# A change to a kernel

A Trainium2 kernel in Tile for eight cores. Each change is traced through the code before it is run; then its result is given, and at the end why.

## The inputs

From the reference program:

~~~python
kernel_name = 'mk_adj_preln_d1_adj_r2_1c4a02'
_drawn_inputs = setup_float32
def setup_float32(seed: int=0):
    np.random.seed(seed)
    _w = jnp.asarray
    def _rec_inputs():
        import jax
        import jax.numpy as jnp
        _gk = jax.random.key(0)
        x = 7.22e-05 + 1 * jax.random.normal(jax.random.fold_in(_gk, 1), (16, 512, 512), jnp.float32)
        _a = jax.random.bernoulli(jax.random.fold_in(_gk, 2), 0.03125, (16, 512, 512))
        _a = jnp.logical_or(_a, jnp.swapaxes(_a, -1, -2))
        _a = jnp.logical_or(_a, jnp.eye(512, dtype=bool))
        _af = _a.astype(jnp.float32)
        _af = _af * jax.random.uniform(jax.random.fold_in(_gk, 3), (16, 512, 512), jnp.float32, 0.05, 4.42607)
        adj = _af
        return (x, adj)
    x, adj = _rec_inputs()
    def _L0_gnn_setup():
        import jax, jax.numpy as jnp
        import numpy as np
        NUM_HEADS = 16
        key = jax.random.key(0)
        ks = jax.random.split(key, 7)
        B, N, D = (16, 256, 512)
        return {'x': jax.random.normal(ks[0], (B, N, D), dtype=jnp.float32), 'spatial_encoding': jax.random.normal(ks[1], (B, N, N), dtype=jnp.float32), 'edge_encoding': jax.random.normal(ks[2], (B, N, N), dtype=jnp.float32), 'Wq': jax.random.normal(ks[3], (D, D), dtype=jnp.float32) * D ** (-0.5), 'Wk': jax.random.normal(ks[4], (D, D), dtype=jnp.float32) * D ** (-0.5), 'Wv': jax.random.normal(ks[5], (D, D), dtype=jnp.float32) * D ** (-0.5), 'Wo': jax.random.normal(ks[6], (D, D), dtype=jnp.float32) * D ** (-0.5)}
    _L0_gnn_all = _L0_gnn_setup()
    _L0_gnn_in = {k: v for k, v in _L0_gnn_all.items() if k in ('Wq', 'Wk', 'Wv', 'Wo')}
    del _L0_gnn_all
    return {'x': x, 'adj': adj, 'L0_gnn_Wq': _L0_gnn_in['Wq'], 'L0_gnn_Wk': _L0_gnn_in['Wk'], 'L0_gnn_Wv': _L0_gnn_in['Wv'], 'L0_gnn_Wo': _L0_gnn_in['Wo']}
def setup_float32(seed=0):
    import zlib
    import numpy as np
    out = dict(_drawn_inputs(seed))
    spreads = {}
    factors = {'L0_gnn_Wq': 3.249, 'L0_gnn_Wk': 3.203}
    for name, (base, spread) in spreads.items():
        noise = np.random.default_rng([zlib.crc32(name.encode()), seed]).standard_normal(out[name].shape)
        drawn = base * np.exp(spread * noise) if base else spread * noise
        out[name] = jnp.asarray(drawn.astype(out[name].dtype))
    for name, factor in factors.items():
        out[name] = (out[name] * factor).astype(out[name].dtype)
    return out
def setup_inputs():
    return {k: jnp.asarray(v).astype(jnp.bfloat16) for k, v in setup_float32(0).items()}
~~~

## The kernel

This version passes the check below.

~~~python
import concourse.bass as bass
import concourse.mybir as mybir
import concourse.tile as tile
from concourse.libnrt import (
    PhysicalAddress,
    get_dma_mask_from_physical,
    logical_to_physical_core_id,
)
BF = mybir.dt.bfloat16
F32 = mybir.dt.float32
AF = mybir.ActivationFunctionType
ALU = mybir.AluOpType
ENG = mybir.EngineType
NB = 2
N = 512
D = 512
T = 4
G = 4
HPG = 4
HD = 32
SCALE = float(D) ** -0.5
EPS = 1e-5
def input_shard_spec():
    ax = ("core_a", "core_b", "hbm")
    return {"x": (ax, None, None), "adj": (ax, None, None)}
def kernel(tc, ins, outs):
    nc = tc.nc
    out = outs[0]
    x, adj = ins["x"], ins["adj"]
    wins = {k: ins["L0_gnn_W" + k] for k in "qkvo"}
    with (
        tc.sbuf_pool(name="const", bufs=1) as cp,
        tc.sbuf_pool(name="work", bufs=2) as wp,
        tc.psum_pool(name="ps", bufs=3) as ps,
    ):
        ident = cp.tile([128, 128], BF, name="ident")
        nc.gpsimd.memset(ident[:], 1.0)
        nc.gpsimd.affine_select(
            out=ident[:], in_=ident[:], compare_op=ALU.is_equal, fill=0.0,
            base=0, pattern=[[-1, 128]], channel_multiplier=1,
        )
        epst = cp.tile([128, 1], F32, name="epst")
        nc.gpsimd.memset(epst[:], EPS)
        chunks = [(0, 0, 4), (1, 0, 2), (1, 2, 2)]
        recv = [cp.tile([128, 7, L * D], BF, name=f"recv{i}") for i, (_, _, L) in enumerate(chunks)]
        xs = [cp.tile([128, T, D], BF, name=f"xs{b}") for b in range(NB)]
        an = [cp.tile([128, T, N], BF, name=f"an{b}") for b in range(NB)]
        wn = {k: cp.tile([128, 4, D], BF, name=f"wn_{k}", tag="wn", bufs=3) for k in "qkvo"}
        wt = {k: cp.tile([128, 4, D], BF, name=f"wt_{k}") for k in "qkvo"}
        def load_x(b, ts, eng):
            eng.dma_start(
                out=xs[b][:, ts, :], in_=x[b].rearrange("(p t) d -> p t d", t=T)[:, ts, :]
            )
        def load_w(k, cs, eng):
            eng.dma_start(
                out=wn[k][:, cs, :], in_=wins[k].rearrange("(c p) d -> p c d", p=128)[:, cs, :]
            )
        def load_adj(b, eng):
            eng.dma_start(out=an[b][:], in_=adj[b].rearrange("(p t) m -> p t m", t=T))
        load_x(0, slice(0, 1), nc.sync)
        load_x(0, slice(1, 2), nc.scalar)
        load_x(0, slice(2, 3), nc.sync)
        load_x(0, slice(3, 4), nc.scalar)
        load_w("q", slice(0, 1), nc.sync)
        load_w("k", slice(0, 1), nc.scalar)
        load_adj(0, nc.sync)
        load_w("q", slice(1, 4), nc.sync)
        load_w("k", slice(1, 4), nc.sync)
        load_w("v", slice(0, 4), nc.sync)
        load_x(1, slice(0, 4), nc.sync)
        load_adj(1, nc.sync)
        load_w("o", slice(0, 4), nc.sync)
        va = [cp.tile([128, T, 16, HD + 1], BF, name=f"va{b}") for b in range(NB)]
        for b in range(NB):
            nc.gpsimd.memset(va[b][:, :, :, HD:HD + 1], 1.0)
        hT = [cp.tile([128, 4, N], BF, name=f"hT{b}", tag="hy", bufs=3) for b in range(NB)]
        ET = [cp.tile([128, T, N], BF, name=f"ET{b}") for b in range(NB)]
        qT = [[cp.tile([128, N], BF, name=f"qT{b}{g}") for g in range(G)] for b in range(NB)]
        kT = [[cp.tile([128, N], BF, name=f"kT{b}{g}") for g in range(G)] for b in range(NB)]
        osb = [cp.tile([128, T, D], BF, name=f"osb{b}") for b in range(NB)]
        oT = [[cp.tile([128, N], BF, name=f"oT{b}{g}") for g in range(G)] for b in range(NB)]
        ysb = [cp.tile([128, T, D], BF, name=f"y{b}", tag="hy", bufs=3) for b in range(NB)]
        def m_tile(dt=F32):
            return ps.tile([128, 2048 // mybir.dt.size(dt)], dt, name="m", tag="m", bufs=2)
        def transpose_n(srcs):
            pt = m_tile(BF)
            for i, s in enumerate(srcs):
                nc.tensor.transpose(pt[:, i * 128:(i + 1) * 128], s, ident[:])
            n = len(srcs)
            return pt[:, :n * 128].rearrange("p (a b) -> p a b", a=n)
        def evac(dst, src, on_act):
            with tc.high_priority():
                if on_act:
                    nc.scalar.copy(dst, src)
                else:
                    nc.vector.tensor_copy(dst, src)
        def w_t(k, eb, on_act=True):
            pt = transpose_n([wn[k][:, eb, dk * 128:(dk + 1) * 128] for dk in range(4)])
            evac(wt[k][:, :, eb * 128:(eb + 1) * 128], pt, on_act)
        xh = [None, None]
        def layernorm(b):
            xh[b] = wp.tile([128, T, D], BF, name="xh", tag="xh", bufs=1)
            st = wp.tile([128, T, 6], F32, name="st")
            mv = wp.tile([128, T, 2], F32, name="mv")
            ln = wp.tile([128, T], F32, name="ln")
            rs = wp.tile([128, T], F32, name="rs")
            for t in range(T):
                nc.vector.bn_stats(st[:, t, :], xs[b][:, t, :])
            for t in range(T):
                nc.vector.bn_aggr(mv[:, t, :], st[:, t, :])
            nc.scalar.activation(ln[:], mv[:, :, 1], AF.Ln, bias=epst[:])
            nc.scalar.activation(rs[:], ln[:], AF.Exp, scale=-0.5)
            for t in range(T):
                nc.vector.tensor_scalar(
                    xh[b][:, t, :], xs[b][:, t, :], mv[:, t, 0:1], rs[:, t:t + 1],
                    ALU.subtract, ALU.mult,
                )
        def h_t(b, t):
            pt = transpose_n([xh[b][:, t, dk * 128:(dk + 1) * 128] for dk in range(4)])
            with tc.high_priority():
                nc.vector.tensor_scalar(hT[b][:, :, t * 128:(t + 1) * 128], pt, 0.0, None, ALU.max)
        def adj_t(b, t):
            cols = an[b][:].rearrange("p t (q u) -> p t u q", u=T)
            pt = transpose_n([cols[:, tt, t, :] for tt in range(T)])
            with tc.high_priority():
                nc.scalar.activation(
                    ET[b][:, t, :].rearrange("p (a c) -> p a c", a=4), pt, AF.Exp, scale=2.0
                )
        def qk(k, b, g):
            dst = (qT if k == "q" else kT)[b][g]
            pm = m_tile()
            for dk in range(4):
                nc.tensor.matmul(
                    pm[:], lhsT=wt[k][:, dk, g * 128:(g + 1) * 128], rhs=hT[b][:, dk, :],
                    start=dk == 0, stop=dk == 3,
                )
            with tc.high_priority():
                if k == "q":
                    nc.vector.tensor_scalar(dst[:], pm[:], SCALE, None, ALU.mult)
                else:
                    nc.vector.tensor_copy(dst[:], pm[:])
        def v_proj(b, t):
            pm = m_tile()
            for dk in range(4):
                nc.tensor.matmul(
                    pm[:], lhsT=hT[b][:, dk, t * 128:(t + 1) * 128], rhs=wt["v"][:, dk, :],
                    start=dk == 0, stop=dk == 3,
                )
            evac(va[b][:, t, :, :HD], pm[:].rearrange("p (h d) -> p h d", d=HD), True)
        Ps = {}
        def visit(b, g, t0, L, u):
            W = 128 * L
            per = 512 // W
            P = wp.tile([128, HPG, per, W], BF, name="P", tag="P", bufs=10)
            Ps[b, g, t0, u] = P
            S = [ps.tile([128, 2, 512], F32, name="S", tag="S", bufs=3) for _ in range(2)]
            with tc.high_priority():
                for i in range(per):
                    mt = u * per + i
                    for h4 in range(HPG):
                        r = slice(h4 * HD, (h4 + 1) * HD)
                        nc.tensor.matmul(
                            S[h4 // 2][:, h4 % 2, i * W:(i + 1) * W],
                            lhsT=kT[b][g][r, mt * 128:(mt + 1) * 128],
                            rhs=qT[b][g][r, t0 * 128:t0 * 128 + W],
                            start=True, stop=True, tile_position=(h4 * HD, 0),
                        )
                for pair in range(2):
                    nc.scalar.activation(
                        P[:, 2 * pair:2 * pair + 2, :, :],
                        S[pair][:].rearrange("p j (i w) -> p j i w", w=W), AF.Exp,
                    )
        def bias(b, g, t0, L, u):
            W = 128 * L
            per = 512 // W
            P = Ps[b, g, t0, u]
            e = ET[b][:, u * per:(u + 1) * per, t0 * 128:t0 * 128 + W]
            nc.vector.tensor_tensor(
                P[:], P[:], e.unsqueeze(1).to_broadcast([128, HPG, per, W]), ALU.mult
            )
        def pv(b, g, t0, L, pair):
            per = 4 // L
            om = m_tile()
            ov = om[:, :L * 2 * (HD + 1)].rearrange("p (l j c) -> p l j c", l=L, j=2)
            for l in range(L):
                for j in range(2):
                    h4 = pair * 2 + j
                    for mt in range(T):
                        nc.tensor.matmul(
                            ov[:, l, j, :],
                            lhsT=Ps[b, g, t0, mt // per][:, h4, mt % per, l * 128:(l + 1) * 128],
                            rhs=va[b][:, mt, g * HPG + h4, :],
                            start=mt == 0, stop=mt == T - 1,
                        )
            rec = wp.tile([128, L, 2, 1], F32, name="rec", tag="rec", bufs=4)
            h0 = (g * HPG + pair * 2) * HD
            with tc.high_priority():
                nc.vector.reciprocal(rec[:], ov[:, :, :, HD:HD + 1])
                nc.vector.tensor_tensor(
                    osb[b][:, t0:t0 + L, h0:h0 + 2 * HD].rearrange("p l (j c) -> p l j c", j=2),
                    ov[:, :, :, :HD], rec[:].to_broadcast([128, L, 2, HD]), ALU.mult,
                )
        def o_t(b, g, t0, L):
            pt = transpose_n([osb[b][:, t0 + l, g * 128:(g + 1) * 128] for l in range(L)])
            with tc.high_priority():
                nc.vector.tensor_copy(
                    oT[b][g][:, t0 * 128:(t0 + L) * 128].rearrange("p (a c) -> p a c", a=L), pt
                )
        def out_proj(b, t):
            pm = m_tile()
            for g in range(G):
                nc.tensor.matmul(
                    pm[:], lhsT=oT[b][g][:, t * 128:(t + 1) * 128], rhs=wt["o"][:, g, :],
                    start=g == 0, stop=g == G - 1,
                )
            with tc.high_priority():
                nc.vector.tensor_tensor(ysb[b][:, t, :], pm[:], xs[b][:, t, :], ALU.add)
        with tc.collective(
            replica_groups=[list(range(8))], shared_outs=[r[:] for r in recv], sems=len(chunks)
        ) as cc:
            def exchange(ci):
                b, t0, L = chunks[ci]
                mine = ysb[b][:, t0:t0 + L, :].rearrange("p t d -> p (t d)")
                for arm in tc.SwitchCoreId([ENG.Pool, ENG.SP], n=128):
                    lead = arm.logical - arm.logical % 8
                    root = logical_to_physical_core_id(lead, arm.node_id_4)
                    if arm.logical == lead:
                        total = 0
                        for r in range(1, 8):
                            other = logical_to_physical_core_id(lead + r, arm.node_id_4)
                            total += bin(get_dma_mask_from_physical(other, root)).count("1")
                        rows = out.rearrange("(r b) (p t) d -> r b p t d", b=NB, t=T)
                        nc.sync.dma_start(
                            out=rows[0, b, :, t0:t0 + L, :], in_=ysb[b][:, t0:t0 + L, :]
                        )
                        if ci == 0:
                            cc.wait_entry_barrier(synchronizes=[])
                        cc.wait_inc(cc.sems[ci], total, acquire=[recv[ci][:]])
                        for r in range(1, 8):
                            nc.sync.dma_start(
                                out=rows[r, b, :, t0:t0 + L, :],
                                in_=recv[ci][:, r - 1, :].rearrange("p (t d) -> p t d", t=L),
                            )
                    else:
                        pa = PhysicalAddress.from_phys(root, node_id=arm.node_id_4)
                        cc.remote_dma(
                            recv[ci][:, arm.logical - lead - 1, :], mine,
                            remote_sem=cc.sems[ci], pid=pa.pnc, routing_id=pa.rid,
                            dma_engine_mask=get_dma_mask_from_physical(int(arm) % 128, root),
                        )
            fill = {
                0: [("at", 0, 0), ("at", 0, 1), ("wt", "q", 1), ("wt", "k", 1)],
                1: [("at", 0, 2), ("at", 0, 3), ("q", 0, 1)],
                2: [("k", 0, 1), ("wt", "v", 0), ("wt", "v", 1)],
                3: [("wt", "v", 2), ("wt", "v", 3), ("v", 0, 0)],
                4: [("v", 0, 1), ("wt", "q", 2), ("wt", "k", 2)],
                5: [("v", 0, 2), ("v", 0, 3)],
                6: [("pv", 0, 0, 0, 4, 0), ("q", 0, 2)],
                7: [("pv", 0, 0, 0, 4, 1), ("k", 0, 2), ("ot", 0, 0, 0, 4)],
                8: [("wt", "q", 3), ("wt", "k", 3), ("ln", 1)],
                9: [("pv", 0, 1, 0, 4, 0), ("q", 0, 3)],
                10: [("pv", 0, 1, 0, 4, 1), ("k", 0, 3), ("ot", 0, 1, 0, 4)],
                11: [("ht", 1, 0), ("ht", 1, 1), ("at", 1, 0), ("at", 1, 1)],
                12: [("ht", 1, 2), ("ht", 1, 3), ("at", 1, 2), ("at", 1, 3)],
                13: [("pv", 0, 2, 0, 4, 0), ("pv", 0, 2, 0, 4, 1)],
                14: [("q", 1, 0), ("wt", "o", 0), ("wt", "o", 1), ("ot", 0, 2, 0, 4)],
                15: [("k", 1, 0), ("wt", "o", 2), ("wt", "o", 3)],
                16: [("q", 1, 1), ("v", 1, 0)],
                17: [("k", 1, 1), ("pv", 0, 3, 0, 4, 0)],
                18: [("q", 1, 2), ("pv", 0, 3, 0, 4, 1)],
                19: [("k", 1, 2), ("ot", 0, 3, 0, 4), ("v", 1, 1)],
                20: [("q", 1, 3), ("v", 1, 2)],
                21: [("k", 1, 3), ("v", 1, 3)],
                22: [("op", 0, 0), ("pv", 1, 0, 0, 2, 0), ("pv", 1, 0, 0, 2, 1)],
                23: [("op", 0, 1), ("op", 0, 2), ("ot", 1, 0, 0, 2)],
                24: [("op", 0, 3), ("ex", 0), ("pv", 1, 1, 0, 2, 0), ("pv", 1, 1, 0, 2, 1)],
                25: [("pv", 1, 2, 0, 2, 0), ("pv", 1, 2, 0, 2, 1), ("ot", 1, 1, 0, 2)],
                26: [("pv", 1, 3, 0, 2, 0), ("pv", 1, 3, 0, 2, 1), ("ot", 1, 2, 0, 2)],
                27: [("ot", 1, 3, 0, 2), ("op", 1, 0)],
                28: [("op", 1, 1), ("ex", 1), ("pv", 1, 0, 2, 2, 0), ("pv", 1, 0, 2, 2, 1)],
                29: [("ot", 1, 0, 2, 2)],
                30: [("pv", 1, 1, 2, 2, 0), ("pv", 1, 1, 2, 2, 1)],
                31: [("ot", 1, 1, 2, 2)],
                32: [("pv", 1, 2, 2, 2, 0), ("pv", 1, 2, 2, 2, 1),
                     ("ot", 1, 2, 2, 2), ("pv", 1, 3, 2, 2, 0), ("pv", 1, 3, 2, 2, 1),
                     ("ot", 1, 3, 2, 2), ("op", 1, 2), ("op", 1, 3), ("ex", 2)],
            }
            ops = {
                "wt": w_t, "at": adj_t, "ht": h_t, "v": v_proj, "pv": pv, "ot": o_t,
                "op": out_proj, "ex": exchange, "ln": layernorm,
                "q": lambda b, g: qk("q", b, g), "k": lambda b, g: qk("k", b, g),
            }
            visits = [(0, g, 0, 4, u) for g in range(G) for u in range(4)]
            visits += [(1, g, t0, 2, u) for t0 in (0, 2) for g in range(G) for u in range(2)]
            with tc.manual_schedule(engines={ENG.PE}):
                warm = m_tile()
                for _ in range(40):
                    nc.tensor.matmul(warm[:, :128], lhsT=ident[:], rhs=ident[:], start=True, stop=True)
                w_t("q", 0)
                w_t("k", 0)
                layernorm(0)
                for t in range(T):
                    h_t(0, t)
                qk("q", 0, 0)
                qk("k", 0, 0)
                for i, v in enumerate(visits):
                    visit(*v)
                    for f in fill[i]:
                        ops[f[0]](*f[1:])
                    bias(*v)
                for f in fill[32]:
                    ops[f[0]](*f[1:])
~~~

## The check

Each version is built for the chip and then run in the instruction-level simulator with its race detector on. The run must end, and the outputs must be finite and agree with the reference within bounds. A version can fail by a data race, a semaphore race, a deadlock, NaN or inf, wrong values, a read of memory that it has not written, or a refusal by the build. The simulator fills memory that was never written with NaN and refuses most reads of bytes that still belong to an earlier tile. Tile gives a tile its slot at its first write; tiles of one tag take their slots in the order in which the code first writes them, while other ready work may be reordered; a deadlock over slots is found when the kernel is built.

## Change 1, to the kernel above

~~~diff
--- before.py
+++ after.py
@@ -39,9 +39,9 @@
             out=ident[:], in_=ident[:], compare_op=ALU.is_equal, fill=0.0,
             base=0, pattern=[[-1, 128]], channel_multiplier=1,
         )
-        epst = cp.tile([128, 1], F32, name="epst")
-        nc.gpsimd.memset(epst[:], EPS)
-        chunks = [(0, 0, 4), (1, 0, 2), (1, 2, 2)]
+        epsn = cp.tile([128, 1], F32, name="epsn")
+        nc.gpsimd.memset(epsn[:], -0.5)
+        chunks = [(0, 0, 4), (1, 0, 2), (1, 2, 1), (1, 3, 1)]
         recv = [cp.tile([128, 7, L * D], BF, name=f"recv{i}") for i, (_, _, L) in enumerate(chunks)]
         xs = [cp.tile([128, T, D], BF, name=f"xs{b}") for b in range(NB)]
         an = [cp.tile([128, T, N], BF, name=f"an{b}") for b in range(NB)]
@@ -94,7 +94,7 @@
                     nc.scalar.copy(dst, src)
                 else:
                     nc.vector.tensor_copy(dst, src)
-        def w_t(k, eb, on_act=True):
+        def w_t(k, eb, on_act=False):
             pt = transpose_n([wn[k][:, eb, dk * 128:(dk + 1) * 128] for dk in range(4)])
             evac(wt[k][:, :, eb * 128:(eb + 1) * 128], pt, on_act)
         xh = [None, None]
@@ -102,14 +102,17 @@
             xh[b] = wp.tile([128, T, D], BF, name="xh", tag="xh", bufs=1)
             st = wp.tile([128, T, 6], F32, name="st")
             mv = wp.tile([128, T, 2], F32, name="mv")
-            ln = wp.tile([128, T], F32, name="ln")
+            ve = wp.tile([128, T], F32, name="ve")
             rs = wp.tile([128, T], F32, name="rs")
             for t in range(T):
                 nc.vector.bn_stats(st[:, t, :], xs[b][:, t, :])
-            for t in range(T):
                 nc.vector.bn_aggr(mv[:, t, :], st[:, t, :])
-            nc.scalar.activation(ln[:], mv[:, :, 1], AF.Ln, bias=epst[:])
-            nc.scalar.activation(rs[:], ln[:], AF.Exp, scale=-0.5)
+                if t % 2 == 1:
+                    h = slice(t - 1, t + 1)
+                    nc.vector.tensor_scalar(ve[:, h], mv[:, h, 1], EPS, None, ALU.add)
+                    nc.gpsimd.tensor_tensor(
+                        rs[:, h], ve[:, h], epsn[:].to_broadcast([128, 2]), ALU.pow
+                    )
             for t in range(T):
                 nc.vector.tensor_scalar(
                     xh[b][:, t, :], xs[b][:, t, :], mv[:, t, 0:1], rs[:, t:t + 1],
@@ -136,9 +139,9 @@
                 )
             with tc.high_priority():
                 if k == "q":
-                    nc.vector.tensor_scalar(dst[:], pm[:], SCALE, None, ALU.mult)
+                    nc.scalar.mul(dst[:], pm[:], SCALE)
                 else:
-                    nc.vector.tensor_copy(dst[:], pm[:])
+                    nc.scalar.copy(dst[:], pm[:])
         def v_proj(b, t):
             pm = m_tile()
             for dk in range(4):
@@ -147,58 +150,67 @@
                     start=dk == 0, stop=dk == 3,
                 )
             evac(va[b][:, t, :, :HD], pm[:].rearrange("p (h d) -> p h d", d=HD), True)
-        Ps = {}
-        def visit(b, g, t0, L, u):
-            W = 128 * L
-            per = 512 // W
-            P = wp.tile([128, HPG, per, W], BF, name="P", tag="P", bufs=10)
-            Ps[b, g, t0, u] = P
-            S = [ps.tile([128, 2, 512], F32, name="S", tag="S", bufs=3) for _ in range(2)]
-            with tc.high_priority():
-                for i in range(per):
-                    mt = u * per + i
-                    for h4 in range(HPG):
+        NV = 32
+        RING = 9
+        ring = cp.tile([128, 4 * RING, 512], BF, name="ring")
+        visits = [(0, g, 0, 4, u) for g in range(G) for u in range(4)]
+        visits += [(1, g, t0, L, u) for t0, L in ((0, 2), (2, 1), (3, 1)) for g in range(G)
+                   for u in range(L)]
+        slot = {}
+        for i, v in enumerate(visits):
+            slot[v] = (i % RING) * 4
+        def triple(k):
+            S = ps.tile([128, 3, 512], F32, name="S", tag="S", bufs=2)
+            units = range(3 * k, min(3 * k + 3, 4 * NV))
+            with tc.high_priority():
+                for i in range(4):
+                    for n, un in enumerate(units):
+                        b, g, t0, L, u = visits[un // 4]
+                        h4, W = un % 4, 128 * L
+                        per = 512 // W
+                        if i >= per:
+                            continue
+                        mt = u * per + i
                         r = slice(h4 * HD, (h4 + 1) * HD)
                         nc.tensor.matmul(
-                            S[h4 // 2][:, h4 % 2, i * W:(i + 1) * W],
+                            S[:, n, i * W:(i + 1) * W],
                             lhsT=kT[b][g][r, mt * 128:(mt + 1) * 128],
                             rhs=qT[b][g][r, t0 * 128:t0 * 128 + W],
                             start=True, stop=True, tile_position=(h4 * HD, 0),
                         )
-                for pair in range(2):
-                    nc.scalar.activation(
-                        P[:, 2 * pair:2 * pair + 2, :, :],
-                        S[pair][:].rearrange("p j (i w) -> p j i w", w=W), AF.Exp,
-                    )
+                s0, n = (3 * k) % (4 * RING), len(units)
+                nc.scalar.activation(ring[:, s0:s0 + n, :], S[:, :n, :], AF.Exp)
         def bias(b, g, t0, L, u):
             W = 128 * L
             per = 512 // W
-            P = Ps[b, g, t0, u]
+            s0 = slot[b, g, t0, L, u]
+            P = ring[:, s0:s0 + 4, :].rearrange("p h (i w) -> p h i w", w=W)
             e = ET[b][:, u * per:(u + 1) * per, t0 * 128:t0 * 128 + W]
             nc.vector.tensor_tensor(
-                P[:], P[:], e.unsqueeze(1).to_broadcast([128, HPG, per, W]), ALU.mult
+                P, P, e.unsqueeze(1).to_broadcast([128, HPG, per, W]), ALU.mult
             )
-        def pv(b, g, t0, L, pair):
+        def pv(b, g, t0, L, h0, nh):
             per = 4 // L
             om = m_tile()
-            ov = om[:, :L * 2 * (HD + 1)].rearrange("p (l j c) -> p l j c", l=L, j=2)
+            ov = om[:, :L * nh * (HD + 1)].rearrange("p (l j c) -> p l j c", l=L, j=nh)
             for l in range(L):
-                for j in range(2):
-                    h4 = pair * 2 + j
+                for j in range(nh):
                     for mt in range(T):
+                        s0 = slot[b, g, t0, L, mt // per] + h0 + j
+                        w0 = (mt % per) * 128 * L + l * 128
                         nc.tensor.matmul(
                             ov[:, l, j, :],
-                            lhsT=Ps[b, g, t0, mt // per][:, h4, mt % per, l * 128:(l + 1) * 128],
-                            rhs=va[b][:, mt, g * HPG + h4, :],
+                            lhsT=ring[:, s0, w0:w0 + 128],
+                            rhs=va[b][:, mt, g * HPG + h0 + j, :],
                             start=mt == 0, stop=mt == T - 1,
                         )
-            rec = wp.tile([128, L, 2, 1], F32, name="rec", tag="rec", bufs=4)
-            h0 = (g * HPG + pair * 2) * HD
+            rec = wp.tile([128, L, nh, 1], F32, name="rec", tag="rec", bufs=4)
+            c0 = (g * HPG + h0) * HD
             with tc.high_priority():
                 nc.vector.reciprocal(rec[:], ov[:, :, :, HD:HD + 1])
                 nc.vector.tensor_tensor(
-                    osb[b][:, t0:t0 + L, h0:h0 + 2 * HD].rearrange("p l (j c) -> p l j c", j=2),
-                    ov[:, :, :, :HD], rec[:].to_broadcast([128, L, 2, HD]), ALU.mult,
+                    osb[b][:, t0:t0 + L, c0:c0 + nh * HD].rearrange("p l (j c) -> p l j c", j=nh),
+                    ov[:, :, :, :HD], rec[:].to_broadcast([128, L, nh, HD]), ALU.mult,
                 )
         def o_t(b, g, t0, L):
             pt = transpose_n([osb[b][:, t0 + l, g * 128:(g + 1) * 128] for l in range(L)])
@@ -254,44 +266,42 @@
                 2: [("k", 0, 1), ("wt", "v", 0), ("wt", "v", 1)],
                 3: [("wt", "v", 2), ("wt", "v", 3), ("v", 0, 0)],
                 4: [("v", 0, 1), ("wt", "q", 2), ("wt", "k", 2)],
-                5: [("v", 0, 2), ("v", 0, 3)],
-                6: [("pv", 0, 0, 0, 4, 0), ("q", 0, 2)],
-                7: [("pv", 0, 0, 0, 4, 1), ("k", 0, 2), ("ot", 0, 0, 0, 4)],
-                8: [("wt", "q", 3), ("wt", "k", 3), ("ln", 1)],
-                9: [("pv", 0, 1, 0, 4, 0), ("q", 0, 3)],
-                10: [("pv", 0, 1, 0, 4, 1), ("k", 0, 3), ("ot", 0, 1, 0, 4)],
-                11: [("ht", 1, 0), ("ht", 1, 1), ("at", 1, 0), ("at", 1, 1)],
+                5: [("q", 0, 2), ("v", 0, 2)],
+                6: [("k", 0, 2), ("v", 0, 3)],
+                7: [("pv", 0, 0, 0, 4, 0, 2), ("pv", 0, 0, 0, 4, 2, 2)],
+                8: [("wt", "q", 3), ("wt", "k", 3), ("ln", 1), ("ot", 0, 0, 0, 4)],
+                9: [("pv", 0, 1, 0, 4, 0, 2), ("q", 0, 3)],
+                10: [("pv", 0, 1, 0, 4, 2, 2), ("k", 0, 3)],
+                11: [("ht", 1, 0), ("ht", 1, 1), ("at", 1, 0), ("at", 1, 1), ("ot", 0, 1, 0, 4)],
                 12: [("ht", 1, 2), ("ht", 1, 3), ("at", 1, 2), ("at", 1, 3)],
-                13: [("pv", 0, 2, 0, 4, 0), ("pv", 0, 2, 0, 4, 1)],
-                14: [("q", 1, 0), ("wt", "o", 0), ("wt", "o", 1), ("ot", 0, 2, 0, 4)],
-                15: [("k", 1, 0), ("wt", "o", 2), ("wt", "o", 3)],
-                16: [("q", 1, 1), ("v", 1, 0)],
-                17: [("k", 1, 1), ("pv", 0, 3, 0, 4, 0)],
-                18: [("q", 1, 2), ("pv", 0, 3, 0, 4, 1)],
-                19: [("k", 1, 2), ("ot", 0, 3, 0, 4), ("v", 1, 1)],
-                20: [("q", 1, 3), ("v", 1, 2)],
-                21: [("k", 1, 3), ("v", 1, 3)],
-                22: [("op", 0, 0), ("pv", 1, 0, 0, 2, 0), ("pv", 1, 0, 0, 2, 1)],
-                23: [("op", 0, 1), ("op", 0, 2), ("ot", 1, 0, 0, 2)],
-                24: [("op", 0, 3), ("ex", 0), ("pv", 1, 1, 0, 2, 0), ("pv", 1, 1, 0, 2, 1)],
-                25: [("pv", 1, 2, 0, 2, 0), ("pv", 1, 2, 0, 2, 1), ("ot", 1, 1, 0, 2)],
-                26: [("pv", 1, 3, 0, 2, 0), ("pv", 1, 3, 0, 2, 1), ("ot", 1, 2, 0, 2)],
-                27: [("ot", 1, 3, 0, 2), ("op", 1, 0)],
-                28: [("op", 1, 1), ("ex", 1), ("pv", 1, 0, 2, 2, 0), ("pv", 1, 0, 2, 2, 1)],
-                29: [("ot", 1, 0, 2, 2)],
-                30: [("pv", 1, 1, 2, 2, 0), ("pv", 1, 1, 2, 2, 1)],
-                31: [("ot", 1, 1, 2, 2)],
-                32: [("pv", 1, 2, 2, 2, 0), ("pv", 1, 2, 2, 2, 1),
-                     ("ot", 1, 2, 2, 2), ("pv", 1, 3, 2, 2, 0), ("pv", 1, 3, 2, 2, 1),
-                     ("ot", 1, 3, 2, 2), ("op", 1, 2), ("op", 1, 3), ("ex", 2)],
+                13: [("pv", 0, 2, 0, 4, 0, 2), ("q", 1, 0)],
+                14: [("pv", 0, 2, 0, 4, 2, 2), ("k", 1, 0)],
+                15: [("q", 1, 1), ("wt", "o", 0), ("wt", "o", 1), ("ot", 0, 2, 0, 4)],
+                16: [("k", 1, 1), ("wt", "o", 2), ("wt", "o", 3)],
+                17: [("pv", 0, 3, 0, 4, 0, 2), ("q", 1, 2)],
+                18: [("pv", 0, 3, 0, 4, 2, 2), ("k", 1, 2)],
+                19: [("q", 1, 3), ("ot", 0, 3, 0, 4), ("op", 0, 0)],
+                20: [("k", 1, 3), ("v", 1, 0), ("op", 0, 1)],
+                21: [("v", 1, 1), ("op", 0, 2), ("v", 1, 2)],
+                22: [("op", 0, 3), ("ex", 0), ("v", 1, 3)],
+                23: [("pv", 1, 0, 0, 2, 0, 4)],
+                24: [("pv", 1, 1, 0, 2, 0, 4), ("ot", 1, 0, 0, 2)],
+                25: [("pv", 1, 2, 0, 2, 0, 4), ("ot", 1, 1, 0, 2)],
+                26: [("pv", 1, 3, 0, 2, 0, 4), ("ot", 1, 2, 0, 2)],
+                27: [("pv", 1, 0, 2, 1, 0, 4), ("ot", 1, 3, 0, 2), ("op", 1, 0)],
+                28: [("op", 1, 1), ("ex", 1), ("pv", 1, 1, 2, 1, 0, 4), ("ot", 1, 0, 2, 1)],
+                29: [("pv", 1, 2, 2, 1, 0, 4), ("ot", 1, 1, 2, 1)],
+                30: [("pv", 1, 3, 2, 1, 0, 4), ("ot", 1, 2, 2, 1)],
+                31: [("pv", 1, 0, 3, 1, 0, 4), ("ot", 1, 3, 2, 1), ("op", 1, 2), ("ex", 2)],
+                32: [("pv", 1, 1, 3, 1, 0, 4), ("ot", 1, 0, 3, 1), ("pv", 1, 2, 3, 1, 0, 4),
+                     ("ot", 1, 1, 3, 1), ("pv", 1, 3, 3, 1, 0, 4),
+                     ("ot", 1, 2, 3, 1), ("ot", 1, 3, 3, 1), ("op", 1, 3), ("ex", 3)],
             }
             ops = {
                 "wt": w_t, "at": adj_t, "ht": h_t, "v": v_proj, "pv": pv, "ot": o_t,
                 "op": out_proj, "ex": exchange, "ln": layernorm,
                 "q": lambda b, g: qk("q", b, g), "k": lambda b, g: qk("k", b, g),
             }
-            visits = [(0, g, 0, 4, u) for g in range(G) for u in range(4)]
-            visits += [(1, g, t0, 2, u) for t0 in (0, 2) for g in range(G) for u in range(2)]
             with tc.manual_schedule(engines={ENG.PE}):
                 warm = m_tile()
                 for _ in range(40):
@@ -303,10 +313,17 @@
                     h_t(0, t)
                 qk("q", 0, 0)
                 qk("k", 0, 0)
+                done = 0
                 for i, v in enumerate(visits):
-                    visit(*v)
-                    for f in fill[i]:
-                        ops[f[0]](*f[1:])
+                    need = -(-4 * (i + 1) // 3)
+                    items = list(fill[i])
+                    while done < need:
+                        triple(done)
+                        done += 1
+                        n = (len(items) + 1) // 2 if done < need else len(items)
+                        for f in items[:n]:
+                            ops[f[0]](*f[1:])
+                        items = items[n:]
                     bias(*v)
                 for f in fill[32]:
                     ops[f[0]](*f[1:])
~~~

### Trace

1. Hunks in order.
 - `epst` becomes `epsn` holding -0.5; `chunks` grows to four, with `(1, 2, 1)` and `(1, 3, 1)`. This touches `recv`, `shared_outs` and `sems`.
 - `w_t` evacuates on VectorE.
 - `layernorm` replaces Ln/Exp by an add and a GpSimd `ALU.pow`, in halves.
 - `qk` evacuates on ScalarE.
 - `visit` and its `P` tiles give way to `ring` (36 units of 512) and `triple` (S of 3 banks, `bufs=2`).
 - `bias` and `pv` address the ring through `slot`; `pv` takes `h0, nh`.
 - `fill` is reordered, and the driver issues triples up to `need`.

2. Names. `epst` was read only by the removed Ln. `epsn` is set by memset before any layernorm. `ve[:, h]` is written by `tensor_scalar` from `mv[:, h, 1]` at odd t. For t=1, h=0:2, and both `bn_aggr` calls stand earlier; for t=3, h=2:4. `rs` is covered fully before the last loop reads `rs[:, t:t + 1]`. The value is (var+eps)^(-0.5), as before. Operands of the pow are all fp32 in SBUF, shape [128,2], so GpSimd touches no PSUM. Whether GpSimd accepts `ALU.pow` in `tensor_tensor` the Trainium skill does not say; this stays a small risk.

3. Moved evacuations. `w_t` copies bf16 PSUM to SBUF on VectorE, and `nc.scalar.mul(dst[:], pm[:], SCALE)` reads fp32 PSUM into bf16 SBUF. Both engines may read PSUM at any element-aligned dtype, by the Trainium skill's PSUM page. The scale still applies to q only.

4. Space. PSUM: S is 3 × 2 KiB × 2 = 6 banks, m is 2, total 8 of 8, exactly full. SBUF: `P` held 10 × 4096 = 40960 bytes; `ring` is 36 × 512 × 2 = 36864. `recv` was 28672 + 2 × 14336 and is now 28672 + 14336 + 2 × 7168, the same 57344. The total falls by about 4 KiB.

5. Visits. 16 for batch 0, then L=2: 4 × 2 = 8, L=1: 4, again 4; 32 = `NV`. Units 128, triples 0..42, the last with units 126 and 127. Since 36 is a multiple of 3, `s0 = (3 * k) % 36` never wraps inside a triple; k=42 gives s0=18, n=2. `slot` of visit i is (i % 9) × 4 = 4i mod 36, the same unit address.

6. Are all S columns that Exp reads written? L=4: per=1, W=512, i=0. L=2: i=0,1 at 256. L=1: i=0..3 at 128. Triple 21 mixes unit 63 (L=4) with 64, 65 (L=2); `if i >= per: continue` handles each unit alone. Triple 42 reads `S[:, :2, :]` only. Every column is covered.

7. Row tiles and banks. Within a triple the three heads differ, e.g. triple 1 has heads 3, 0, 1, so row tiles 96, 0, 32 can run together. Each writes `S[:, n, ...]`, one whole 2 KiB bank per n. A bank therefore sees one row tile per slot life, and reuse of a slot waits for the Exp that read it. The single-matmul groups with `start=True` clear bits only, so earlier columns in that bank survive. The Exp read spans three banks with 1536 elements, below ScalarE's 4K PSUM limit.

8. Driver. need = ceil(4(i+1)/3): i=0 gives 2, i=1 gives 3, i=2 gives 4, i=15 gives 22, i=31 gives 43. The increment is always 1 or 2, so the while body runs in each trip and the last pass takes all items; none is dropped. All units of visit i precede `bias(*v)`.

9. A triple may contain heads of visit i+1. Are their q/k written in time?
 - Triple 5 (units 15–17) comes in i=3: q(0,1) in fill 1, k in fill 2.
 - Triple 10 (30–32) in i=7: q(0,2) fill 5, k fill 6, after weights in 4.
 - Triple 16 (48–50) in i=12: fills 9, 10.
 - Triple 21 in i=15: q(1,0) fill 13, k fill 14, after `ht` in 11 and 12.
 - Triple 24 (72–74) in i=18: fills 15, 16.
 - Triple 26 (78–80) in i=19: fills 17, 18.
 - Triple 29 (87–89) in i=21: fills 19, 20.
 
 The closest, triples 10, 21 and 29, have their k in the preceding trip.

10. Could a ring slot be overwritten before its pv? Visit i is replaced by visit i+9.
 - Visit 0 → 9: triple 12, trip 9; pv(0,0) in fill 7.
 - Visit 4 → 13: unit 52 is in triple 17, trip 12; pv(0,1) ends in 10.
 - Visit 8 → 17: unit 68, triple 22, trip 16; pv(0,2) ends in 14.
 - Visit 12 → 21: triple 28, trip 21; pv(0,3) ends in 18.
 - Visit 16 → 25: unit 100, triple 33, trip 24; pv(1,0,0,2) in 23.
 - Visit 18 → 27: triple 36, trip 27; pv in 24.
 - Visit 20 → 29: triple 38, trip 28; pv in 25.
 - Visit 22 → 31: triple 41, trip 30; pv in 26.
 
 The tightest is visit 16, one trip ahead.

11. pv after bias. pv(0,0) in 7 follows bias of visits 0–3; pv(1,0,0,2) in 23 follows 16, 17; pv(1,3,0,2) in 26 follows 22, 23; pv(1,0,2,1) in 27 follows 24; pv(1,3,2,1) in 30 follows 27; fill 32 follows 31. `slot[..., mt // per]`: L=1 gives u=0, `w0 = mt*128`; L=2, mt=3, l=1 gives u=1, w0 = 256+128, inside the unit. `ov` takes at most 264 of 512 columns; its groups run one after another in the bank, so clearing bits harms no open group.

12. Other inputs. v(0,0..3) are in fills 3–6, before 7; v(1,*) in 20–22, before 23. ET[0] tiles 0,1 come in fill 0, tiles 2,3 in 1, before bias with u=2; ET[1] in 11, 12. `ot` follows its pv everywhere: (0,3) in 19 after 18, (1,3,0,2) in 27 after 26, (1,0,3,1) in 32 after 31. `op` 0,0 in 19 follows ot(0,3) and weights o in 15, 16. op(1,2) in 31 follows ot(1,3,2,1) there, then ex 2; op(1,3) precedes ex 3.

13. Slots and deadlock. Tag hy: hT0, hT1, ysb0 (19), ysb1 (27) takes hT0's slot, last read by k(0,3) in 10. Tag wn: o waits for v's last transpose in 3 and is needed in 15; that load stands last among the sync loads. xh has one slot: layernorm(1) in 8 follows `h_t(0, ...)`. PE order: a triple's Exp waits only for pv matmuls already earlier on PE, and pv waits only for earlier bias; no cycle forms.

14. Exchange. `sems=len(chunks)` gives four; `recv[3]` is [128,7,512], its rearrange with t=1 matches row `t0:t0+1`. Sender slice and destination are both 512 wide. Each chunk waits on its own semaphore with its own `total`, and ex 0 to 3 run in order, so the entry barrier stays first.

15. Weighing. No ordering, bank, range or slot fault was found; the residual doubt is acceptance of `ALU.pow` on GpSimd. The riskiest new access is the Exp write over visit 16's ring units by triple 33, closed by `23: [("pv", 1, 0, 0, 2, 0, 4)]`, one trip earlier. The forecast is a pass.

Verdict before the run: it passes the check (chance of passing: 88 in 100).

### Result

The version passed the check.

## Why change 1 passed

A near version read memory that it had not written, or went out of bounds:

~~~text
concourse.bass_interp.WorkerFailure: Worker process crashed during simulation: 1 (exit code 1), 2 (exit code 1), 3 (exit code 1), 4 (exit code 1), 5 (exit code 1), 6 (exit code 1), 7 (exit code 1), 8 (exit code 1)
Worker 1 raised RuntimeError: Attempt to read data for sbuf tensor kT02_155 (id: 40) accessed memory that's uninitialized
(The other workers' errors are in this exception's `raised`, and on stderr.)
~~~

From that version to this one:

~~~diff
--- before.py
+++ after.py
@@ -267,7 +267,7 @@
                 3: [("wt", "v", 2), ("wt", "v", 3), ("v", 0, 0)],
                 4: [("v", 0, 1), ("wt", "q", 2), ("wt", "k", 2)],
-                5: [("v", 0, 2), ("v", 0, 3)],
-                6: [("pv", 0, 0, 0, 4, 0, 2), ("q", 0, 2)],
-                7: [("pv", 0, 0, 0, 4, 2, 2), ("k", 0, 2)],
+                5: [("q", 0, 2), ("v", 0, 2)],
+                6: [("k", 0, 2), ("v", 0, 3)],
+                7: [("pv", 0, 0, 0, 4, 0, 2), ("pv", 0, 0, 0, 4, 2, 2)],
                 8: [("wt", "q", 3), ("wt", "k", 3), ("ln", 1), ("ot", 0, 0, 0, 4)],
                 9: [("pv", 0, 1, 0, 4, 0, 2), ("q", 0, 3)],
@@ -281,7 +281,7 @@
                 17: [("pv", 0, 3, 0, 4, 0, 2), ("q", 1, 2)],
                 18: [("pv", 0, 3, 0, 4, 2, 2), ("k", 1, 2)],
-                19: [("ot", 0, 3, 0, 4), ("v", 1, 0), ("op", 0, 0)],
-                20: [("q", 1, 3), ("v", 1, 1), ("op", 0, 1)],
-                21: [("k", 1, 3), ("op", 0, 2), ("v", 1, 2)],
+                19: [("q", 1, 3), ("ot", 0, 3, 0, 4), ("op", 0, 0)],
+                20: [("k", 1, 3), ("v", 1, 0), ("op", 0, 1)],
+                21: [("v", 1, 1), ("op", 0, 2), ("v", 1, 2)],
                 22: [("op", 0, 3), ("ex", 0), ("v", 1, 3)],
                 23: [("pv", 1, 0, 0, 2, 0, 4)],
~~~

The weak place is that a triple can hold a unit of the next visit. At i=7 `need` is ceil(32/3) = 11. Ten triples were done at i=6, so trip 7 runs triple 10 alone, before any of `fill[7]`. Its units are 30, 31 and 32; unit 32 is head 0 of visit 8, `(0, 2, 0, 4, 0)`, which reads `qT[0][2]` and `kT[0][2]`. Both must therefore be issued by trip 6.

The passing lines do that: `5: [("q", 0, 2), ("v", 0, 2)]` and `6: [("k", 0, 2), ("v", 0, 3)]`.

The near version had q in 6 but `("k", 0, 2)` in `fill[7]`, after triple 10. The matmul's lhsT then read `kT02`, which nothing had written: exactly the tensor in the message. The rule comes from the code's issue order, since Tile can only order a read after a write that the code has already issued, and from the check's statement that unwritten memory is refused.

The second differing hunk was probably not at fault. Trip 21 runs triples 28 and 29, and two of its three items, k(1,3) first, went between them; unit 88 is in triple 29.

The trace in hindsight. The forecast was right, and step 9 decided it: it placed triple 10 in i=7 with q in fill 5 and k in fill 6, the very place where the near version failed.

A false statement stands in step 9: "The closest, triples 10, 21 and 29, have their k in the preceding trip". Triples 5 and 26 do too: k(0,1) is in fill 2 for trip 3, and k(1,2) in fill 18 for trip 19. The two "waits only" of step 13 are too narrow as well: an Exp also waits for its own triple's matmuls, and pv also waits for the copies of `v_proj` into `va` and for a free `m` slot. All of these are issued earlier in the code, so its conclusion holds.

The other recounted numbers stand: the first two of visit 16's ring units are overwritten by triple 33 in trip 24, and 43 triples cover 128 units.

Step 2 left `ALU.pow` on GpSimd open; the pass settles that the build and simulator accept it, not the chip. Step 15 named the ring overwrite as riskiest; the near run shows that the q/k lookahead was at least as tight.

To carry over. When work is regrouped so that one group reaches into the next visit, compute for each group the trip it is issued in, and check that every operand of its last unit is written by an item issued before it in the code.
